# A change to a kernel

A Trainium2 kernel in raw Bass. Each change is traced through the code before it is run; then its result is given, and at the end why.

## The inputs

The reference program's inputs, by name, type and shape:

~~~text
x: float32 [8, 256, 256]
ctx_2048: float32 [8, 64, 256]
mask_BxS2_bk0: bool [8, 64]
L0_attn_A_factors: float32 [5, 2, 2]
L0_attn_W_b_rank: float32 [256, 64]
L0_attn_W_b_state: float32 [64, 32]
L0_attn_W_c_rank: float32 [32, 64]
L0_attn_W_c_model: float32 [64, 256]
L0_attn_D_vec: float32 [256]
L0_ffn_gate_w: float32 [1024, 256]
L0_ffn_gate_b: float32 [1024]
L0_ffn_val_w: float32 [1024, 256]
L0_ffn_val_b: float32 [1024]
L0_ffn_out_w: float32 [256, 1024]
L0_ffn_out_b: float32 [256]
L1_attn_W_in: float32 [256, 768]
L1_attn_b_in: float32 [768]
L1_attn_W_out: float32 [256, 256]
L1_attn_b_out: float32 [256]
L1_xattn_wq: float32 [256, 2048]
L1_xattn_wk: float32 [256, 512]
L1_xattn_wv: float32 [256, 512]
L1_xattn_wo: float32 [2048, 256]
L1_xattn_wk_ctx: float32 [256, 512]
L1_xattn_wv_ctx: float32 [256, 512]
L1_xattn_q_norm_w: float32 [128]
L1_xattn_k_norm_w: float32 [128]
L1_ffn_weight: float32 [256, 256]
L1_ffn_scale: float32 [256]
L1_ffn_expert_masks: float32 [32, 256, 256]
L1_ffn_router_w: float32 [32, 256]
~~~

## The kernel

This version passes the check below. Parts that the changes do not touch are left out, as marked.

~~~python
import numpy as np
import concourse.bass as bass
from concourse import mybir
from contextlib import ExitStack
B, S, D = 8, 256, 256
P = 128
J, C = S // P, D // P
T = 64
R, NS = 64, 32
LV = 5
HID = 1024
HC = HID // P
NH, DH = 16, 16
XH, XG, XD = 16, 4, 128
GH = XH // XG
# ... lines 16 to 32 left out
MIX, CROSS, FFN, SELF, HYBRID, MOE = range(6)
def decoder_kernel(nc, I, out, rows, results):
# ... lines 35 to 37 left out
    with ExitStack() as ctx:
# ... lines 39 to 73 left out
        wq = sb("wq", [P, C, XH * XD])
# ... lines 75 to 78 left out
        wo = sb("wo", [P, XH, D])
# ... lines 80 to 119 left out
        PS = ctx.enter_context(nc.psum_tensor("PS", [P, 8, 512], F32))
        def bank(n, k=1):
# ... lines 122 to 132 left out
        s_x = sem("s_x")
# ... lines 134 to 157 left out
        e_q, e_qs, e_qb, e_qa, e_qv, e_rq, e_qf, e_qt, e_qc, e_s, e_mx, e_nm, e_e, e_ri, \
            e_p, e_t, e_pta, e_ptd, e_pv, e_oc, e_y, e_yf = (
                sem(n) for n in ("e_q", "e_qs", "e_qb", "e_qa", "e_qv", "e_rq",
                                 "e_qf", "e_qt", "e_qc", "e_s", "e_mx", "e_nm", "e_e", "e_ri", "e_p",
                                 "e_t", "e_pta", "e_ptd", "e_pv", "e_oc", "e_y", "e_yf"))
        f_l, f_lg, f_m, f_i, f_if, f_oh, f_nm, f_e, f_row = (
            sem(n) for n in ("f_l", "f_lg", "f_m", "f_i", "f_if", "f_oh", "f_nm", "f_e", "f_row"))
# ... lines 165 to 205 left out
        def after(eng, s, value):
            if type(value) is not int or value > 0:
# ... lines 208 to 213 left out
        ternaries = cut(0, (3 * C * HID,), BF, early)
        wstage = EW[:, :, :].rearrange("p e n -> p (e n)").bitcast(F32)[:, 0:3 * C * HID]
        spare = EW[:, :, :].rearrange("p e n -> p (e n)").bitcast(F32)
        mring = cut(0, (4, C * D), F32, spare); ering = cut(2048, (4, C * D), BF, spare)
        experts_dram = results.rearrange("(e p) d -> e p d", p=P).bitcast(BF)
        bSC = cut(5120, (J, T)); bP = cut(5248, (J, T)); bPT = cut(5376, (S,))
        junk = cut(0, (C * HID // B,))
        b_nm = small[:, 0:2]; b_sum = small[:, 2:4]; b_ri = small[:, 4:6]; b_rv = small[:, 6:8]
        cXQ = cut(0, (J, D)); cR = cut(512, (J, P)); cXT = cut(768, (C, S), BF); cRT = cut(1024, (S,), BF)
        cHS = cut(1152, (HID,)); cH = cut(2176, (2, HID)); cHR = cut(4224, (HID,)); cHT = cut(5248, (HC, P), BF)
        c_gx = small[:, 8:10]; c_sx = small[:, 12:14]; c_hm = small[:, 22:23]; c_sh = small[:, 24:26]; c_so = small[:, 26:28]
        c_neg = small[:, 448:450]; c_off = small[:, 450:452]
        c_rb = small[:, 452:456].bitcast(BF)[:, 0:6].rearrange("p (j i) -> p j i", j=J)
        c_r1 = small[:, 456:458]; c_r2 = small[:, 458:460]
        c_cur = small[:, 460:468].rearrange("p (a k) -> p a k", a=2)
        g_row = small[:, 468:500]; g_any = small[:, 500:501]; g_low = small[:, 501:502]; g_last = small[:, 502:503]
        g_half = small[:, 504:506]; g_both = small[:, 506:508]; g_unit = small[:, 508:509]
        dQ = cut(0, (2, 2, S)); dK = cut(1024, (2, 2, 2, S)); dP = cut(3072, (2, 4, 3 * P))
        dV = cut(6400, (2, J, NH, 2 * DH)); dY = cut(6912, (J, D), F32, spare)
        dPT = cut(0, (2, 4, 3 * P), F32, early); dOT = cut(3072, (C, S), F32, early); dR = cut(3584, (S,), F32, early)
        d_ones = cut(7424, (2, 2 * DH), F32, spare); d_mask = cut(7488, (P,), BF, spare)
        d_neg = small[:, 32:48].rearrange("p (a j r) -> p a j r", a=2, j=2)
        d_half = small[:, 48:50]; d_bq = small[:, 50:52]
        eKR = cut(0, (3, 512), F32, early2); eKB = cut(1536, (2, 512), F32, early2)
        eKF = cut(2560, (3, 512), F32, early2)
        eP = cut(0, (4, 1152)); ePT = cut(4608, (1280,))
        eQA = cut(5888, (2, 512)); eQB = cut(6912, (2, 512)); eQT = cut(7936, (512,))
        eKT = cut(3072, (2, XG, KEYS), F32, spare)
        eXT = cut(5632, (2, C, T + S), F32, spare)
        flat_in = w_in[:, :, :].rearrange("p c n -> p (c n)")
        eVB = [flat_in[:, 0:512], cut(6912, (512,), F32, spare)]
        eVA = [flat_in[:, 512:1024], cut(7424, (512,), F32, spare)]
        eVC = [flat_in[:, 1024:1536], w_out[:, :, :].rearrange("p c n -> p (c n)")]
        eVD = [cut(0, (512,), F32, spare), cut(512, (512,), F32, spare)]
        eSQ = mask[:, :, :].rearrange("p b t -> p (b t)")
        eOT = cut(0, (XH, S), F32, early)
        e_ks = small[:, 112:124].rearrange("p (a b) -> p a b", a=3)
        e_kp = small[:, 124:136].rearrange("p (a b) -> p a b", a=3)
        e_rks = small[:, 136:148].rearrange("p (a b) -> p a b", a=3)
        e_q2 = small[:, 148:156].rearrange("p (a b) -> p a b", a=2)
        e_q3 = small[:, 440:448].rearrange("p (a b) -> p a b", a=2)
        e_rqs = small[:, 432:440].rearrange("p (a b) -> p a b", a=2)
        e_max = small[:, 164:168]
        e_neg = small[:, 168:176].rearrange("p (a b) -> p a b", a=2)
        e_sum = small[:, 176:184].rearrange("p (a b) -> p a b", a=2)
        e_inv = small[:, 184:188]
        sIN = cut(0, (RING, 2, D))
        sXH = cut(2048, (RING, 2, C * P), BF); sXM = cut(3072, (RING, 2, C * P), BF)
        sXL = cut(4096, (RING, 2, C * P), BF); sR = cut(5120, (RING, 2 * C * P))
        fOH = cut(7168, (TOK, NE), BF); fSLOT = cut(0, (TOK, NE))
        before = cut(7424, (P,), BF); onesb = cut(7488, (P,), BF)
        lower = cut(7552, (NE,)); upto = cut(7584, (NE,)); tilesB = cut(7616, (P,)); past = cut(7744, (TILES,))
        fLG = cut(7808, (J, NE)); fE = cut(7872, (J, NE)); fBASE = cut(7936, (NE,))
        zeros = cosT[:, :, :].rearrange("p j d -> p (j d)")
        sY = cut(0, (RING, QT, D), F32, early)[0:HT]
        fROW = cut(0, (TOK, D), F32, early2)
        fBACK = cut(0, (TOK, D))
        f_m8 = small[:, 192:208].rearrange("p (a b) -> p a b", a=2)
        f_i8 = small[:, 208:224].bitcast(U32).rearrange("p (a b) -> p a b", a=2)
        f_if_ = small[:, 224:226]; f_neg = small[:, 226:228]
        f_sm = small[:, 232:248]; f_w = small[:, 248:264]
        f_slot = small[:, 264:280]; f_slotu = small[:, 280:296].bitcast(U32)
        f_tiles = small[0:NE, 296:297]; f_incl = small[0:NE, 297:298]
        f_ex = small[0:1, 304:304 + TILES]; f_exu = small[0:1, 368:368 + TILES].bitcast(U32)
        mark = {}
        @block.vector
        def _(dve):
            count = [0]
            def const(ins, name=None):
                count[0] += 1
                ins.then_inc(s_c, 1)
                dve.wait_ge(s_c, count[0])
                if name:
                    mark[name] = count[0]
            def ln_stats(phase, b):
                n = phase * B + b
                if phase == MIX:
                    dve.wait_ge(s_lx, 16)
                else:
                    dve.wait_ge(s_x, n - B + 1)
                if phase == FFN:
                    after(dve, c_ap, b)
                for j in range(J):
                    last = dve.bn_stats(st[:, j, :], tokens(b, j))
                last.then_inc(s_bn, 1)
                held(dve, s_bn, n + 1)
                for j in range(J):
                    last = dve.bn_aggr(mv[:, j, :], st[:, j, :])
                last.then_inc(s_mv, 1)
            def tokens(b, j):
                return X[:, ds(b, 1), j, :].rearrange("p a d -> p (a d)")
            def batch(b):
                return X[:, ds(b, 1), :, :].rearrange("p a j d -> p (a j) d")
            def ln_apply(phase, b):
                n = phase * B + b
                dve.wait_ge(s_rs, n + 1)
                dve.wait_ge(s_xtp, n)
                for j in range(J):
                    last = dve.tensor_scalar(XN[:, j, :], tokens(b, j), mv[:, j, 0:1], rstd[:, j:j + 1],
                                             ALU.subtract, ALU.mult)
                last.then_inc(s_xn, 1)
            def prepare(b, par):
                dve.wait_ge(c_ap, b + 1)
                dve.tensor_reduce(c_gx, XN[:, :, :], AX.X, ALU.max, apply_absolute_value=True).then_inc(c_q, 1)
                dve.wait_ge(c_q, 3 * b + 1)
                dve.tensor_scalar(c_gx, c_gx, 1e-5, 1.0 / 127, ALU.max, ALU.mult).then_inc(c_q, 1)
                dve.wait_ge(c_q, 3 * b + 2)
                dve.wait_ge(s_xn, FFN * B + b)
                dve.wait_ge(c_r, b + 1)
                for k in range(2):
                    dve.tensor_scalar(c_cur[:, par, 2 * k:2 * k + 2], c_gx, gam[:, k:k + 1], None, ALU.mult)
                dve.reciprocal(c_sx, c_gx).then_inc(c_q, 1)
            def bias_rows():
                dve.wait_ge(s_l2, 16 * 5)
                const(dve.tensor_reduce(g_row, ident[:, :].rearrange("p (q k) -> p k q", q=4), AX.X, ALU.add))
                const(dve.tensor_reduce(g_half, ident[:, :].rearrange("p (h k) -> p h k", h=2), AX.X, ALU.add))
                const(dve.tensor_tensor(g_both, g_half, rgam[:, 0:2], ALU.mult))
                dve.tensor_reduce(g_any, g_row[:, 0:9], AX.X, ALU.add)
                dve.tensor_reduce(g_low, g_row[:, 3:9], AX.X, ALU.add, negate=True)
                dve.tensor_reduce(g_last, g_row[:, 6:9], AX.X, ALU.add, negate=True)
                const(dve.tensor_reduce(g_unit, g_both, AX.X, ALU.add))
                const(dve.tensor_scalar(biasF, biasF, g_unit, None, ALU.mult))
                const(dve.tensor_copy(biasV, biasF))
                const(dve.scalar_tensor_tensor(biasF, biasV, g_low, biasF, ALU.mult, ALU.add))
                const(dve.tensor_copy(biasV, biasF))
                const(dve.scalar_tensor_tensor(biasF, biasV, g_last, biasF, ALU.mult, ALU.add))
                const(dve.tensor_scalar(biasB, biasF, g_any, None, ALU.mult), "bias")
            def ternary(dst, src, scale):
                const(dve.tensor_scalar(src, src, scale, MAGIC, ALU.mult, ALU.add))
# ... lines 343 to 346 left out
            for lv in range(LV):
                v = [fly[:, k, :].rearrange("r (a i c) -> r a i c", i=2, c=2 ** (LV - 1 - lv))
                     for k in (lv % 2, (lv + 1) % 2)]
                for o in range(2):
                    f = 4 * lv + o
                    const(dve.tensor_scalar(v[1][:, :, o, :], v[0][:, :, 0, :], factors[:, f:f + 1], None, ALU.mult))
                    const(dve.scalar_tensor_tensor(v[1][:, :, o, :], v[0][:, :, 1, :], factors[:, f + 2:f + 3],
                                                   v[1][:, :, o, :], ALU.mult, ALU.add), "fly")
# ... lines 355 to 360 left out
            for c in range(C):
                const(dve.tensor_copy(mix[:, c, :], PS[:, 3 + c, 0:D]))
                const(dve.scalar_tensor_tensor(mix[:, c, c * P:(c + 1) * P], ident[:, :], dvec[:, c:c + 1],
                                               PS[:, 3 + c, c * P:(c + 1) * P], ALU.mult, ALU.add), "mix")
# ... lines 365 to 368 left out
            def mixer(b, nxt):
# ... lines 370 to 372 left out
                dve.tensor_tensor(batch(b), batch(b), bank(1).rearrange("p (j d) -> p j d", j=J), ALU.add)\
                    .then_inc(s_x, 1)
            over_batches(dve, MIX, mixer)
            dve.wait_ge(s_abs, 3 * B)
            const(dve.tensor_reduce(wsum[:, :], wpart[:, :, :], AX.X, ALU.add), "wsum")
# ... lines 378 to 380 left out
            def clip(b, k):
# ... lines 382 to 385 left out
                dve.tensor_scalar(w, w, -1.0, MAGIC, ALU.max, ALU.add).then_inc(s_clip, 1)
            def read_out(b):
                dve.wait_ge(b_o2, b + 1)
                dve.tensor_tensor(batch(b), batch(b), bank(3).rearrange("p (j d) -> p j d", j=J), ALU.add)\
                    .then_inc(s_x, 1)
            def cross(b):
                last = type(b) is int and b == B - 1
# ... lines 393 to 395 left out
                dve.scalar_tensor_tensor(bSC, PS[:, 1, 0:J * T].rearrange("p (j t) -> p j t", j=J),
                                         1.0 / 16, bc(mbias[:, ds(b, 1), :], [P, J, T]),
                                         ALU.mult, ALU.add).then_inc(b_c, 1)
                dve.wait_ge(b_c, b + 1)
                dve.tensor_reduce(b_nm, bSC, AX.X, ALU.max, negate=True).then_inc(b_m, 1)
                if type(b) is not int or b > 0:
                    read_out(b - 1)
                if not last:
                    ln_stats(*((FFN, 0) if type(b) is int and b == B - 2 else (CROSS, b + 2)))
# ... lines 405 to 440 left out
            def narrow(b, j, at=7):
# ... lines 442 to 444 left out
                dve.scalar_tensor_tensor(tokens(b, j), PS[:, at, 0:D], c_so[:, j:j + 1], tokens(b, j), ALU.mult, ALU.add)\
                    .then_inc(s_x if j else c_y, 1)
            def ffn(b, par, left):
                for j in range(J):
# ... lines 449 to 456 left out
                    elif type(b) is not int or b > 0:
# ... lines 458 to 469 left out
            def self_keys(b, par):
                dve.wait_ge(d_pk, b + 1)
                for e in range(2):
                    for m in range(2):
                        last = dve.tensor_scalar(dK[:, par, e, m, :], PS[:, 7, m * S:(m + 1) * S],
                                                 bqk[:, 2 + m:3 + m], d_half[:, e:e + 1], ALU.add, ALU.mult)
                last.then_inc(d_k, 1)
            def self_values(b, par):
# ... lines 478 to 481 left out
                for e in range(2):
                    last = dve.tensor_tensor(dst[:, :, :, e, e, :], src[:, :, :, e, :],
                                             bc(bias[:, :, e, :].unsqueeze(1), [P, J, NH // 2, DH]), ALU.add)
# ... lines 485 to 492 left out
            def self_finish(b):
                dve.wait_ge(d_y, b + 1)
                dve.wait_ge(s_x, SELF * B + b)
                dve.tensor_tensor(dY, bank(7).rearrange("p (j d) -> p j d", j=J),
                                  bc(b_o[:, :].unsqueeze(1), [P, J, D]), ALU.add).then_inc(d_yb, 1)
                dve.wait_ge(d_yb, b + 1)
                dve.tensor_tensor(batch(b), batch(b), dY, ALU.add).then_inc(s_x, 1)
# ... lines 500 to 504 left out
            def square_key(b, k):
                at = rows_of(k)
                dve.wait_ge(e_sq, 3 * b + k + 1)
                dve.tensor_reduce(e_ks[at, k, :], eKF[at, k, :].rearrange("p (g d) -> p g d", g=XG),
                                  AX.X, ALU.add).then_inc(e_ssq, 1)
            def turn_key(b, k):
# ... lines 511 to 517 left out
                else:
# ... lines 519 to 527 left out
                    dve.tensor_tensor(eKF[:, k, :], eKF[:, k, :], eKB[:, k - 1, :], ALU.add).then_inc(e_ka, 1)
# ... lines 529 to 539 left out
            def self_attention(b, par, nxt):
                former = type(b) is not int or b > 0
                more = nxt[0] == SELF
                for i in range(4):
# ... lines 544 to 552 left out
                    if i == 0:
                        if former:
# ... lines 555 to 557 left out
                    if i == 2:
                        if former:
# ... lines 560 to 562 left out
                    if i == 3 and former:
                        self_finish(b - 1)
                    if i >= 1 or former:
                        self_turned(u - 1, (i - 1) % 4)
                    if i == 3 and not former:
# ... lines 568 to 571 left out
                        for k in range(3):
                            turn_key(0, k)
            const(dve.tensor_reduce(d_half, hmask[:, :].rearrange("p (a e) -> p e a", e=2), AX.X, ALU.add))
            const(dve.tensor_scalar(d_bq, bqk[:, 0:2], 0.25, None, ALU.mult))
            const(dve.tensor_copy(d_mask, causal[:, 0, 0:P]), "self")
            self_keys(0, 0)
            over_pairs(dve, SELF, self_attention)
            self_normalise(B - 1, 0)
            self_turned(4 * B - 1, 3)
            self_normalise(B - 1, 1)
            self_finish(B - 1)
            def rotate_query(v, i):
                j = i // XG
                dve.wait_ge(e_qs, v + 1)
                after(dve, e_qt, v - 1)
                dve.tensor_tensor(eQA[:, i % 2, :].rearrange("p (g d) -> p g d", g=GH),
                                  PS[:, 1, :].rearrange("p (g d) -> p g d", g=GH),
                                  bc(cosq[:, j, :].unsqueeze(1), [P, GH, XD]), ALU.mult)
                q = PS[:, 1, :].rearrange("p (g u v) -> p g u v", g=GH, u=2)
                qb = eQB[:, i % 2, :].rearrange("p (g u v) -> p g u v", g=GH, u=2)
                for h in range(2):
                    last = dve.tensor_tensor(qb[:, :, h, :], q[:, :, 1 - h, :],
                                             bc(sinq[:, j, 64 * h:64 * h + 64].unsqueeze(1), [P, GH, 64]), ALU.mult)
                last.then_inc(e_qa, 1)
            def finish_query(v, i):
                dve.wait_ge(e_qa, v + 1)
                dve.tensor_tensor(eQA[:, i % 2, :], eQA[:, i % 2, :], eQB[:, i % 2, :], ALU.add).then_inc(e_qb, 1)
                dve.wait_ge(e_qb, v + 1)
                dve.wait_ge(e_rq, v + 1)
                q = eQA[:, i % 2, :].rearrange("p (g d) -> p g d", g=GH)
                dve.tensor_tensor(q, q, bc(e_rqs[:, i % 2, :].unsqueeze(2), [P, GH, XD]), ALU.mult).then_inc(e_qf, 1)
            def probs(i, t):
                j = i // XG
                return eP[:, i % 4, STARTS[j][t]:STARTS[j][t] + WIDTHS[j][t]]
            def masked_max(v, i, tiles):
                j = i // XG
                after(dve, e_nm, v)
                after(dve, e_t, v - 3)
                for t in tiles:
                    n = WIDTHS[j][t]
                    at = 352 if t == GH - 1 else 288 + QB * (2 - t % 2) - n
                    held(dve, e_s, GH * v + t + 1)
                    dve.tensor_tensor_reduce(probs(i, t), PS[:, 3 + t % 2, 0:n], kmask[:, at:at + n],
                                             1.0, LOWEST, ALU.add, ALU.max, e_max[:, t:t + 1]).then_inc(e_mx, 1)
                if GH - 1 not in tiles:
                    return
                dve.wait_ge(e_mx, GH * v + GH)
                dve.tensor_scalar(e_neg[:, i % 2, :], e_max, -1.0, None, ALU.mult).then_inc(e_nm, 1)
            def normalise(v, i):
                dve.wait_ge(e_e, v + 1)
                dve.reciprocal(e_inv, e_sum[:, i % 2, :]).then_inc(e_ri, 1)
                dve.wait_ge(e_ri, v + 1)
                for t in range(GH):
                    last = dve.tensor_scalar(probs(i, t), probs(i, t), e_inv[:, t:t + 1], None, ALU.mult)
                last.then_inc(e_p, 1)
            def turned_probs(v, i):
                dve.wait_ge(e_t, v + 1)
                after(dve, e_pv, v)
                if i >= XG:
                    dve.tensor_copy(ePT[:, 512:1024], PS[:, 6, :])
                dve.tensor_copy(ePT[0:HALF, 1024:1024 + P], PS[0:HALF, 6 + i // XG, 0:P])
# ... lines 633 to 639 stand in the diff
                for i in range(8):
                    u = 8 * b + i
                    further = [i + k < 8 or nxt[0] == HYBRID for k in range(4)]
                    if i >= 2 or former:
                        turned_probs(u - 2, (i - 2) % 8)
                    if further[1]:
                        masked_max(u + 1, (i + 1) % 8, (0, 1))
                    if further[2]:
                        finish_query(u + 2, (i + 2) % 8)
                    normalise(u, i)
                    if i == 0:
                        ln_stats(*nxt)
                    if i == 1:
                        ln_apply(*nxt)
                    if 2 <= i <= 4 and nxt[0] == HYBRID:
                        square_key(nxt[1], i - 2)
                    if i == 4:
                        if nxt[0] == HYBRID:
                            turn_key(nxt[1], 0)
                            turn_key(nxt[1], 1)
                        if former:
                            hybrid_finish(b - 1, 1)
                    if i == 5 and nxt[0] == HYBRID:
                        turn_key(nxt[1], 2)
                    if i == 7:
                        hybrid_finish(b, 0)
                    if further[1]:
                        masked_max(u + 1, (i + 1) % 8, (2, 3))
                    if further[3]:
                        rotate_query(u + 3, (i + 3) % 8)
            dve.wait_ge(s_x, HYBRID * B)
            const(dve.memset(ePT[0:HALF, 1024 + P:1280], 0.0))
            const(dve.memset(ePT[HALF:P, 1024:1024 + P], 0.0), "blocks")
            for v in range(3):
                rotate_query(v, v)
                if v < 2:
                    finish_query(v, v)
            masked_max(0, 0, (0, 1))
            masked_max(0, 0, (2, 3))
            over_pairs(dve, HYBRID, hybrid)
            for i in (6, 7):
                turned_probs(8 * B - 8 + i, i)
            hybrid_finish(B - 1, 1)
            ln_stats(MOE, 1)
            dve.wait_ge(s_x, MOE * B)
            dve.wait_ge(s_cleared, 16)
            const(dve.tensor_scalar(before, causal[:, 0, 0:P], 0.0, None, ALU.is_lt))
            const(dve.tensor_copy(onesb, ones[:, :]))
            const(dve.tensor_scalar(lower[0:NE, :], causal[0:NE, 0, 0:NE], 0.0, None, ALU.is_lt))
            const(dve.tensor_tensor(upto[0:NE, :], lower[0:NE, :], ident[0:NE, 0:NE], ALU.add), "routing")
            def route(b):
                if type(b) is not int or b + 1 < B:
                    dve.wait_ge(f_row, b + 1)
                    ln_apply(MOE, b + 1)
                dve.wait_ge(f_e, b)
                dve.wait_ge(f_l, b + 1)
                dve.tensor_copy(fLG, PS[:, 7, 0:J * NE].rearrange("p (j e) -> p j e", j=J)).then_inc(f_lg, 1)
                if type(b) is not int or b + 2 < B:
                    ln_stats(MOE, b + 2)
                held(dve, f_lg, b + 1)
                for j in range(J):
# ... lines 701 to 721 left out
            const(dve.tensor_scalar(f_tiles, PS[0:NE, 2, 0:1], 1.0 / HT, 0.5 - 0.5 / HT, ALU.mult, ALU.add))
            const(dve.tensor_scalar(f_tiles, f_tiles, MAGIC, None, ALU.add))
# ... lines 724 to 730 left out
            const(dve.tensor_tensor(fSLOT, PS[:, 1, :].rearrange("p (i e) -> p i e", e=NE),
                                    bc(fBASE.unsqueeze(1), [P, TOK, NE]), ALU.add))
            const(dve.tensor_tensor(fSLOT, fSLOT, fOH, ALU.mult))
            const(dve.tensor_reduce(f_slot, fSLOT, AX.X, ALU.add))
# ... lines 735 to 750 left out
            def experts(n):
                for k in range(RING):
# ... lines 753 to 756 left out
                    elif type(n) is not int or n > 0:
# ... lines 758 to 761 left out
            for b in range(B):
                for j in range(J):
# ... lines 764 to 766 left out
                    last = dve.scalar_tensor_tensor(X[:, b, j, :], fBACK[:, i, :], f_w[:, i:i + 1], X[:, b, j, :],
                                                    ALU.mult, ALU.add)
                last.then_inc(s_x, 1)
        @block.sync
        def _(sp):
# ... lines 772 to 798 left out
            for dst, name in ((wq, "wq"), (wk, "wk"), (wv, "wv"), (wkc, "wkc"), (wvc, "wvc"), (wo, "wo"),
# ... lines 800 to 827 left out
            over_pairs(sp, HYBRID, doubled)
            sp.wait_ge(s_x, MOE * B)
# ... lines 830 to 844 left out
            with sp.Fori(0, B) as b:
                sp.wait_ge(s_x, MOE * B + b + 1)
# ... lines 847 to 850 left out
        def _(pool):
# ... lines 852 to 860 left out
            def rstds(phase, b):
                n = phase * B + b
                held(pool, s_mv, n + 1)
                pool.tensor_scalar(ve[:, :], mv[:, :, 1], LN_EPS, None, ALU.add).then_inc(s_ve, 1)
# ... lines 865 to 890 left out
            def out_bias(b):
                pool.wait_ge(c_ap, b + 1)
                pool.tensor_tensor(X[:, ds(b, 1), :, :].rearrange("p a j d -> p (a j) d"),
                                   X[:, ds(b, 1), :, :].rearrange("p a j d -> p (a j) d"),
                                   bc(ffo_b[:, :].unsqueeze(1), [P, J, D]), ALU.add).then_inc(c_xb, 1)
# ... lines 896 to 904 left out
            pool.wait_ge(s_x, CROSS * B)
# ... lines 906 to 938 left out
            def key_scales(b, k):
                at = rows_of(k)
                held(pool, e_ssq, 3 * b + k + 1)
                pool.tensor_scalar(e_kp[at, k, :], e_ks[at, k, :], RMS_EPS * XD, None, ALU.add).then_inc(e_ve, 1)
                pool.wait_ge(e_ve, 3 * b + k + 1)
                pool.tensor_tensor(e_rks[at, k, :], e_kp[at, k, :], halves[at, 0:XG], ALU.pow).then_inc(e_rk, 1)
            def query_scales(v, i):
                after(pool, e_qf, v - 1)
                held(pool, e_qs, v + 1)
                pool.tensor_scalar(e_q3[:, i % 2, :], e_q2[:, i % 2, :], RMS_EPS * XD, None, ALU.add).then_inc(e_qv, 1)
                pool.wait_ge(e_qv, v + 1)
                pool.tensor_tensor(e_rqs[:, i % 2, :], e_q3[:, i % 2, :], halves[:, 0:GH], ALU.pow).then_inc(e_rq, 1)
            def hybrid(b, par, nxt):
                more = nxt[0] == HYBRID
# ... lines 953 to 974 left out
            over_pairs(pool, HYBRID, hybrid)
# ... lines 976 to 997 left out
        def _(act):
            def turned_copy(b, par, at):
                act.wait_ge(s_xtp, HYBRID * B + b + 1)
# ... lines 1001 to 1083 left out
            def ffn(b, par, left):
                for j in range(J):
                    if j == 1:
                        evict(b, 0)
                    elif type(b) is not int or b > 0:
# ... lines 1089 to 1135 left out
            def self_attention(b, par, nxt):
                former = type(b) is not int or b > 0
                more = nxt[0] == SELF
                for i in range(4):
                    u = 4 * b + i
                    if i >= 1 or former:
# ... lines 1142 to 1191 left out
            def outputs(b, i):
                j, g = i // XG, i % XG
                act.wait_ge(e_pv, 8 * b + i + 1)
                if g == 0:
                    after(act, e_y, J * b + (j - 1))
                act.activation(eOT[:, GH * g:GH * g + GH, j * P:(j + 1) * P].rearrange("p h (t q) -> p h t q", t=4),
# ... lines 1198 to 1205 left out
            def hybrid(b, par, nxt):
                former = type(b) is not int or b > 0
                more = nxt[0] == HYBRID
                for i in range(8):
                    u = 8 * b + i
                    further = [i + k < 8 or more for k in range(4)]
                    if i >= 2 or former:
# ... lines 1213 to 1232 left out
                    elif former:
# ... lines 1234 to 1251 left out
            over_pairs(act, HYBRID, hybrid)
# ... lines 1253 to 1274 left out
            def parts(n):
                for k in range(RING):
# ... lines 1277 to 1284 left out
                    elif type(n) is not int or n > 0:
# ... lines 1286 to 1290 left out
        def _(pe):
            def product(dst, lhs, rhs, first=True, last=True):
                return pe.matmul(dst, lhs, rhs, start=first, stop=last)
# ... lines 1294 to 1315 left out
            product(PS[0:NS, 1, 0:D], fly[:, LV % 2, :], wbrT[:, :])
            product(PS[0:NS, 2, 0:D], wcrT[:, :], wcm[:, :]).then_inc(s_pp, 1)
            pe.wait_ge(s_c, mark["folds"])
            for c in range(C):
                last = product(PS[:, 3 + c, 0:D], b_fold[:, c * P:(c + 1) * P], c_fold[:, :])
# ... lines 1321 to 1323 left out
            def mixer(b, nxt):
                pe.wait_ge(s_xt, b + 1)
                pe.wait_ge(s_x, b)
                for j in range(J):
                    for c in range(C):
                        last = product(PS[:, 1, j * D:(j + 1) * D], XT[:, c, j * P:(j + 1) * P], mix[:, c, :],
# ... lines 1330 to 1334 left out
            product(PS[:, 7, 0:3], ones[:, :], wsum[:, :]).then_inc(s_ps, 1)
            def cross_scores(b):
                pe.wait_ge(s_xt, CROSS * B + b + 1)
                pe.wait_ge(b_c, b)
                for j in range(J):
                    for c in range(C):
                        last = product(PS[:, 1, j * T:(j + 1) * T], XT[:, c, j * P:(j + 1) * P],
                                       ctxT[:, c, ds(b, 1), :].rearrange("p a t -> p (a t)"), c == 0, c == C - 1)
                last.then_inc(b_s, 1)
            def cross(b, nxt):
# ... lines 1345 to 1352 left out
                pe.wait_ge(s_x, CROSS * B + b)
                for j in range(J):
                    last = product(PS[:, 3, j * D:(j + 1) * D], bPT[0:T, j * P:(j + 1) * P],
# ... lines 1356 to 1359 left out
            pe.wait_ge(s_x, CROSS * B)
            cross_scores(0)
            over_batches(pe, CROSS, cross)
            def project(b, part, done):
                pe.wait_ge(s_xt, SELF * B + b + 1)
                for m in range(2):
                    for c in range(C):
                        last = product(PS[:, 7, m * S:(m + 1) * S], w_in[:, c, (2 * part + m) * P:(2 * part + m + 1) * P],
                                       XT[:, c, :], c == 0, c == C - 1)
                last.then_inc(done, 1)
            def project_values(b):
                pe.wait_ge(s_xt, SELF * B + b + 1)
                for j in range(J):
                    for c in range(C):
                        last = product(PS[:, 7, j * D:(j + 1) * D], XT[:, c, j * P:(j + 1) * P],
                                       w_in[:, c, 2 * D:3 * D], c == 0, c == C - 1)
                last.then_inc(d_pl, 1)
            def widen(first, weights, group, j):
                for n in range(2):
                    for c in range(C):
                        product(PS[:, first + n, :], cXT[:, c, j * P:(j + 1) * P], weights[:, c, 512 * n:512 * n + 512],
                                c == 0, False)
                for n in range(2):
                    rows = slice(32 * (group + n), 32 * (group + n) + 32)
                    last = product(PS[:, first + n, :], cRT[rows, j * P:(j + 1) * P], biasB[rows, :], False, True)
# ... lines 1385 to 1403 left out
            def down(b, j, at=7):
# ... lines 1405 to 1407 left out
                elif type(b) is not int or b > 0:
                    pe.wait_ge(s_x, FFN * B + b)
                for m in range(HC):
                    last = product(PS[:, at, 0:D], cHT[:, m, :], outT[:, m, :], m == 0, m == HC - 1)
                last.then_inc(c_o, 1)
            def ffn(b, par, left):
                for j in range(J):
# ... lines 1415 to 1420 left out
                    elif type(b) is not int or b > 0:
# ... lines 1422 to 1432 left out
            pe.wait_ge(s_x, FFN * B)
# ... lines 1434 to 1442 left out
            def project_out(b):
                pe.wait_ge(d_o, 2 * b + 2)
                for j in range(J):
                    for c in range(C):
                        last = product(PS[:, 7, j * D:(j + 1) * D], dOT[:, c, j * P:(j + 1) * P], w_out[:, c, :],
                                       c == 0, c == C - 1)
                last.then_inc(d_y, 1)
            def keys(b, par, k, at=2):
                if k:
                    pe.wait_ge(s_xt, HYBRID * B + b + 1)
                else:
                    pe.wait_ge(e_ct, b + 1)
                for c in range(C):
                    if k:
                        last = product(PS[:, at, :], eXT[:, par, c, T + (k - 1) * P:T + k * P], wk[:, c, :],
                                       c == 0, c == C - 1)
                    else:
                        product(PS[T:P, at, :], eCT[:, c, :], wvc[:, c, :], c == 0, c == C - 1)
                        last = product(PS[0:T, at, :], eCT[:, c, :], wkc[:, c, :], c == 0, c == C - 1)
# ... lines 1462 to 1469 left out
            def self_scores(b, i, par):
# ... lines 1471 to 1475 left out
                for at, n, j in ((0, P, 0), (P, 2 * P, 1)):
                    for r in range(4):
                        rows = slice(2 * DH * r, 2 * DH * (r + 1))
                        product(PS[:, r, at:at + n], dQ[rows, par, m, j * P:(j + 1) * P], dK[rows, par, e, m, 0:n],
                                j == 0, False)
                for r in range(4):
                    last = product(PS[:, r, :].rearrange("p (j n) -> p j n", j=2)[:, :, 0:P], identb[:, :],
# ... lines 1483 to 1493 left out
            def self_outputs(b, i, par):
                u, m, e = 4 * b + i, i // 2, i % 2
                pe.wait_ge(d_pd, 2 * u + 2)
                pe.wait_ge(d_pt, 2 * u + 2)
                if i == 0:
                    pe.wait_ge(d_vv, b + 1)
                if e == 0:
                    after(pe, d_o, 2 * b + m)
                for summed in range(2):
                    for k in range(2):
                        for r in range(4):
                            weights = d_ones[:, e, :] if summed else dV[:, par, k, 8 * m + 2 * r + e, :]
                            last = product(PS[2 * DH * r:2 * DH * (r + 1), 6, summed * S + k * P:(summed + 1) * S], weights,
                                           dPT[:, i % 2, r, 2 * P * k:2 * P + P * k], e + k + summed == 0, e + k + summed == 3)
                last.then_inc(d_pv, 1)
            def self_attention(b, par, nxt):
                former = type(b) is not int or b > 0
                more = nxt[0] == SELF
                for i in range(4):
                    u = 4 * b + i
                    self_scores(b, i, par)
                    if i >= 1 or former:
                        self_turn(u - 1, (i - 1) % 4, 0)
                        self_turn(u - 1, (i - 1) % 4, 1)
                    if i == 0:
                        after(pe, d_yb, b - 1)
                        project_values(b)
                    if i == 1:
                        pe.wait_ge(d_vv, b + 1)
                        xt_turn(*nxt, 7)
                    if i == 2 and more:
                        pe.wait_ge(d_q, b + 2)
                        project(nxt[1], 1, d_pk)
                    if i == 2 and not more:
                        pe.wait_ge(e_kr, 1)
                        keys(0, 0, 1, 7)
                    if i == 3 and former:
                        if more:
                            pe.wait_ge(d_k, b + 2)
                        else:
                            pe.wait_ge(e_kr, 3)
                        project_out(b - 1)
                    if i >= 1 or former:
                        self_turn(u - 1, (i - 1) % 4, 2)
                        self_turn(u - 1, (i - 1) % 4, 3)
                    if i == 1 and more:
                        project(nxt[1], 0, d_pq)
                    if i == 1 and not more:
                        pe.wait_ge(s_xt, HYBRID * B + 1)
                        keys(0, 0, 0, 7)
                    if i == 2 and not more:
                        pe.wait_ge(e_kr, 2)
                        keys(0, 0, 2, 7)
                    if i >= 2:
                        self_outputs(b, i - 2, par)
                    elif former:
                        self_outputs(b - 1, i + 2, 1 - par)
            pe.wait_ge(s_x, SELF * B)
            pe.wait_ge(d_zero, 5)
            over_pairs(pe, SELF, self_attention)
            for r in range(4):
                self_turn(4 * B - 1, 3, r)
            self_outputs(B - 1, 2, 1)
# ... lines 1557 to 1567 stand in the diff
                last.then_inc(e_v, 1)
            def raw_query(v, i, par):
                j, g = i // XG, i % XG
                after(pe, e_qa, v)
                for c in range(C):
                    last = product(PS[:, 1, :], eXT[:, par, c, T + j * P:T + (j + 1) * P],
                                   wq[:, c, 512 * g:512 * g + 512], c == 0, c == C - 1)
                last.then_inc(e_q, 1)
            def turn_query(v, i):
                pe.wait_ge(e_qf, v + 1)
                for h in range(GH):
                    last = pe.transpose(PS[:, 2, h * P:(h + 1) * P], eQA[:, i % 2, h * XD:(h + 1) * XD], ident[:, :])
                last.then_inc(e_qt, 1)
            def scores(v, i, par, tiles):
                j, g = i // XG, i % XG
                pe.wait_ge(e_qc, v + 1)
                for t in tiles:
                    after(pe, e_mx, GH * v + t - 1)
                    full = WIDTHS[j][0]
                    if t == GH - 1:
                        product(PS[:, 4, 0:HALF], eQT[:, t * P:(t + 1) * P], eKT[:, par, g, full:full + HALF])
                        product(PS[:, 4, HALF:HALF + full], eQT[:, t * P:(t + 1) * P], eKT[:, par, g, 0:full]).then_inc(e_s, 1)
                    else:
                        product(PS[:, 3 + t % 2, 0:WIDTHS[j][t]], eQT[:, t * P:(t + 1) * P],
                                eKT[:, par, g, 0:WIDTHS[j][t]]).then_inc(e_s, 1)
            def turn_probs(v, i):
                j = i // XG
                pe.wait_ge(e_p, v + 1)
                full = WIDTHS[j][0] // P
                for t in range(GH):
                    for k in range(full):
                        at = STARTS[j][t] + k * P + (HALF if t == GH - 1 else 0)
                        pe.transpose(PS[:, 5 + k, t * P:(t + 1) * P], eP[:, i % 4, at:at + P], ident[:, :])
                ends = STARTS[j][2] + P * full
                pe.transpose(PS[:, 5 + full, 0:P], eP[:, i % 4, ends:ends + P], ident[:, :]).then_inc(e_t, 1)
            def outputs(v, i, par):
                j, g = i // XG, i % XG
                at = slice(g * XD, (g + 1) * XD)
                pe.wait_ge(e_pta, v + 1)
                after(pe, e_oc, v)
                product(PS[:, 0, :], eVA[par][:, at], ePT[:, 0:512], True, False)
                pe.wait_ge(e_ptd, v + 1)
                if j == 1:
                    product(PS[:, 0, :], eVB[par][:, at], ePT[:, 512:1024], False, False)
                ends = eVC[par] if j else eVD[par]
                product(PS[:, 0, 256:512], ends[:, at], ePT[:, 1024:1280], False, True).then_inc(e_pv, 1)
            def hybrid(b, par, nxt):
                former = type(b) is not int or b > 0
                more = nxt[0] == HYBRID
                for i in range(8):
                    u = 8 * b + i
                    further = [i + k < 8 or more for k in range(4)]
                    pars = [par if i + k < 8 else 1 - par for k in range(4)]
                    if further[1]:
                        scores(u + 1, (i + 1) % 8, pars[1], (0, 1))
                    if i < 7:
                        pe.wait_ge(e_qc, u + 2)
                    if i == 0:
                        values(b, par, 0)
                    if i == 2:
                        xt_turn(*nxt, 2)
                    if i == 3 and more:
                        keys(nxt[1], 1 - par, 2)
                    if i == 5 and more:
                        turn_keys(nxt[1], 0)
                    if i == 6 and more:
                        turn_keys(nxt[1], 2)
                    if further[3]:
                        raw_query(u + 3, (i + 3) % 8, pars[3])
                    if i == 2:
                        pe.wait_ge(s_twice, 48 * b + 48)
                    if i >= 2:
                        outputs(u - 2, i - 2, par)
                    elif former:
                        outputs(u - 2, i + 6, 1 - par)
                    if i == 0:
                        pe.wait_ge(e_vr, 2 * b + 1)
                        values(b, par, 1)
                    if i == 1 and more:
# ... lines 1647 to 1654 stand in the diff
                    if i == 7:
                        hybrid_out(b, 0)
                    if further[1]:
                        scores(u + 1, (i + 1) % 8, pars[1], (2, 3))
                    if further[2]:
                        if i == 0:
                            pe.wait_ge(e_vr, 2 * b + 2)
                        if i == 1 and more:
                            pe.wait_ge(e_kr, 3 * b + 4)
                        if i == 2 and more:
                            pe.wait_ge(e_kr, 3 * b + 5)
                        if i == 2 and not more:
# ... lines 1667 to 1674 stand in the diff
                            pe.wait_ge(e_kc, 3 * b + 6)
# ... lines 1676 to 1681 stand in the diff
            for k in range(3):
                turn_keys(0, k, (0, 3, 2)[k])
            raw_query(1, 1, 0)
            pe.wait_ge(s_x, HYBRID * B)
            pe.wait_ge(e_kc, 3)
            turn_query(0, 0)
            scores(0, 0, 0, (0, 1))
            raw_query(2, 2, 0)
            scores(0, 0, 0, (2, 3))
            turn_query(1, 1)
            pe.wait_ge(s_c, mark["blocks"])
            over_pairs(pe, HYBRID, hybrid)
            outputs(8 * B - 2, 6, 1)
            turn_probs(8 * B - 1, 7)
            outputs(8 * B - 1, 7, 1)
            pe.wait_ge(e_yf, B)
            hybrid_out(B - 1, 1)
            def route(b, nxt):
                pe.wait_ge(s_xt, MOE * B + b + 1)
                pe.wait_ge(f_lg, b)
                for j in range(J):
                    for c in range(C):
                        last = product(PS[:, 7, j * NE:(j + 1) * NE], XT[:, c, j * P:(j + 1) * P], rwT[:, c, :],
                                       c == 0, c == C - 1)
                last.then_inc(f_l, 1)
                if nxt[0] == MOE:
                    xt_turn(*nxt)
            over_batches(pe, MOE, route)
            pe.wait_ge(s_c, mark["routing"])
            pe.wait_ge(f_oh, B)
            for i in range(TOK):
                last = product(PS[0:NE, 2, 0:1], fOH[:, i, :], onesb[:, 0:1], i == 0, i == TOK - 1)
            last.then_inc(f_count, 1)
            product(PS[:, 1, :], before, fOH.rearrange("p i e -> p (i e)"), True, False)
            for i in range(TOK - 1):
                last = product(PS[:, 1, (i + 1) * NE:].rearrange("p (i e) -> p i e", e=NE), onesb,
                               bc(fOH[:, i:i + 1, :], [P, TOK - 1 - i, NE]), False, i == TOK - 2)
            last.then_inc(f_rank, 1)
            pe.wait_ge(s_c, mark["tiles"])
            product(PS[:, 3, 0:NE], tilesB[0:NE, :], lower[0:NE, :])
            product(PS[0:NE, 4, 0:1], upto[0:NE, :], f_tiles).then_inc(f_base, 1)
            pe.wait_ge(s_c, mark["past"])
            product(PS[:, 5, 0:TILES], ones[0:NE, :], past[0:NE, :]).then_inc(f_tex, 1)
            pe.wait_ge(s_c, mark["experts"])
            pe.wait_ge(s_ew, 64)
            registers = [pe.alloc_register(f"expert{t}") for t in range(QT)]
            def apply(k, u):
                pe.load(registers, f_exu[0:1, ds(QT * u, QT)])
                expert = [bass.RuntimeValue.of_register_unchecked(r, min_val=0, max_val=NE - 1) for r in registers]
                after(pe, f_yo, u - 1)
                held(pe, f_xl, u + 1)
                for t in range(QT):
                    for m, part in enumerate((sXH, sXM, sXL)):
                        for c in range(C):
                            last = product(PS[0:HT, 4 + 2 * (k % 2) + t // 2, t % 2 * D:(t % 2 + 1) * D],
                                           part[:, k, t // 2, c * P + t % 2 * HT:c * P + t % 2 * HT + HT],
                                           EW[:, ds(expert[t], 1), c * D:(c + 1) * D].rearrange("p a d -> p (a d)"),
                                           m == 0 and c == 0, m == 2 and c == C - 1)
                last.then_inc(f_y, 1)
            def experts(n):
                for k in range(RING):
                    u = RING * n + k
# ... lines 1744 to 1752 left out
                    elif type(n) is not int or n > 0:
# ... lines 1754 to 1757 left out
def kernel(**inputs):
# ... lines 1759 to 1772 left out
    arrays = {
# ... lines 1774 to 1785 left out
        "wkc": f["L1_xattn_wk_ctx"], "wvc": f["L1_xattn_wv_ctx"], "wo": f["L1_xattn_wo"],
# ... lines 1787 to 1805 left out
~~~

## The check

Each version is built for the chip and then run in the instruction-level simulator with its race detector on. The run must end, and the outputs must be finite and agree with the reference within bounds. A version can fail by a data race, a semaphore race, a deadlock, NaN or inf, wrong values, a read of memory that it has not written, or a refusal by the build. The simulator fills memory that was never written with NaN and refuses most reads of bytes that still belong to an earlier tile. The race detector takes semaphore waits and drains, with what follows from them, as order. Queue order serves between TensorE's matmuls and transposes, except in the row-tile case below; on another engine it does not order a compute instruction's write after an earlier compute instruction's read, whatever the distance. It also counts as data races, when nothing orders them, two engines on one PSUM bank and 32-partition quadrant, reads included; two matmuls from different row tiles of one tiling mode into one bank and quadrant; and two Pool instructions in which different Q7 cores both read or both write the same 16 partitions, the cores being counted from each operand's start partition. A wait on an engine's compute instruction covers its earlier compute instructions. Most reads of SBUF or PSUM bytes last written under another tensor's name are refused, padding included.

## Change 1, to the kernel above

~~~diff
--- before.py
+++ after.py
@@ -633,7 +633,7 @@
                 dve.tensor_copy(ePT[HALF:P, 1024 + P:1280], PS[HALF:P, 6 + i // XG, 0:P]).then_inc(e_ptd, 1)
             def hybrid_finish(b, j):
                 dve.wait_ge(e_y, J * b + j + 1)
-                dve.tensor_tensor(tokens(b, j), tokens(b, j), PS[:, 2, 0:D], ALU.add)\
+                dve.tensor_tensor(tokens(b, j), tokens(b, j), PS[:, 7 if j else 2, 0:D], ALU.add)\
                     .then_inc(s_x if j else e_yf, 1)
             def hybrid(b, par, nxt):
                 former = type(b) is not int or b > 0
@@ -1557,11 +1557,13 @@
             self_outputs(B - 1, 3, 1)
             pe.wait_ge(d_yb, B - 1)
             project_out(B - 1)
-            def hybrid_out(b, j):
+            def hybrid_out(b, j, heads=range(XH)):
                 pe.wait_ge(e_oc, 8 * b + XG * (j + 1))
-                for h in range(XH):
-                    last = product(PS[:, 2, 0:D], eOT[:, h, j * P:(j + 1) * P], wo[:, h, :], h == 0, h == XH - 1)
-                last.then_inc(e_y, 1)
+                for h in heads:
+                    last = product(PS[:, 7 if j else 2, 0:D], eOT[:, h, j * P:(j + 1) * P], wo[:, h, :],
+                                   h == 0, h == XH - 1)
+                if heads[-1] == XH - 1:
+                    last.then_inc(e_y, 1)
             def values(b, par, k):
                 for c in range(C):
                     last = product(PS[:, 2, :], eXT[:, par, c, k * P:(k + 1) * P], wv[:, c, :], c == 0, c == C - 1)
@@ -1647,8 +1649,10 @@
                         keys(nxt[1], 1 - par, 0)
                     if i == 2 and more:
                         keys(nxt[1], 1 - par, 1)
+                    if i == 3 and former:
+                        hybrid_out(b - 1, 1, range(XH // 2))
                     if i == 4 and former:
-                        hybrid_out(b - 1, 1)
+                        hybrid_out(b - 1, 1, range(XH // 2, XH))
                     if i == 5 and more:
                         pe.wait_ge(e_kc, 3 * b + 4)
                         turn_keys(nxt[1], 1)
@@ -1667,8 +1671,6 @@
                             pe.wait_ge(s_xt, MOE * B + 1)
                         if i == 3 and more:
                             pe.wait_ge(e_kr, 3 * b + 6)
-                        if i == 4 and former:
-                            pe.wait_ge(s_x, HYBRID * B + b)
                         if i == 5 and more:
                             pe.wait_ge(e_kc, 3 * b + 5)
                         if i == 6 and more:
@@ -1676,6 +1678,8 @@
                         if i == 7:
                             pe.wait_ge(e_yf, b + 1)
                         turn_query(u + 2, (i + 2) % 8)
+                    if i == 5 and former:
+                        pe.wait_ge(s_x, HYBRID * B + b)
                     if i >= 1 or former:
                         turn_probs(u - 1, (i - 1) % 8)
             raw_query(0, 0, 0)
~~~

### Trace

1. The hunks, in diff order.
 - DVE `hybrid_finish`: the j=1 half reads `PS[:, 7, 0:256]` instead of bank 2. The j=0 half stays on bank 2. Increments are unchanged (`s_x` for j=1, `e_yf` for j=0).
 - PE `hybrid_out`: gains a `heads` argument. Bank is 7 for j=1. `e_y` is incremented only when the last head is 15.
 - PE trip i=3 gains heads 0..7 of `hybrid_out(b - 1, 1, ...)`, and trip i=4 keeps heads 8..15.
 - PE trip i=4 loses `wait_ge(s_x, HYBRID * B + b)` before `turn_query`.
 - PE trip i=5 gains the same wait before `turn_probs(u - 1, 4)`.
 - The unedited tail call `hybrid_out(B - 1, 1)` now also targets bank 7.

2. Split accumulation. Trip 3 issues h=0..7 with start at h==0 and no stop. Trip 4 issues h=8..15 with stop at 15, `heads[-1]` is 15, and `e_y` is raised once. Does `last` exist in both calls? The loop body sets it. Is another group started in bank 7 between them? In between stand the rest of trip 3 (`scores` on banks 3/4, `turn_query` on bank 2, `turn_probs(u-1, 2)`) and the front of trip 4 (`scores` on banks 3/4, `raw_query` on bank 1, `outputs` on bank 0). `turn_probs` for j=0 has `full = WIDTHS[0][0] // P`. DVE `turned_probs` reads the end block from bank `6 + i // XG`, so full is 1 for j=0 and 2 for j=1, giving banks 5, 6 and 5, 6, 7. Head 2 touches 5 and 6, and so does head 3 at the end of trip 4. A `first_mm` clears bits only in its own bank, so bank 7's partial sum survives.

3. Bank 7 before the first half. The previous writer is `turn_probs(8b-1, 7)` at trip 0, and its DVE reader is `turned_probs(8b-1)` with `e_ptd`. PE at trip 1 runs `outputs(8b-1, ...)`, which has `pe.wait_ge(e_ptd, v + 1)`, that is 8b. The trip 3 matmul comes after that wait.

4. Input `eOT` at trip 3. `pe.wait_ge(e_oc, 8 * b + XG * (j + 1))` with batch b-1 and j=1 asks for 8b. ACT reaches that after copying `outputs(8b-1)`, issued by PE at trip 1. No later PE work is needed, so the earlier wait makes no cycle. ACT rewrites the j=1 half at head 4 of b only after `e_y` reaches 2b, raised by the second half at trip 4. Head 4's `outputs` is issued at trip 6.

5. Bank 7 after the second half inside the loop. The next writer is `turn_probs(8b+4, 4)` at trip 5. Just before it stands `pe.wait_ge(s_x, HYBRID * B + b)`, met when DVE's `hybrid_finish(b-1, 1)` completes. DVE does that in its trip 4, needing `e_y` = 2b from PE trip 4. The unread `turn_key` lines aside, its printed needs there (such as `e_e`, and `e_qs` of head 6 from PE trip 3) come from before PE's trip 5 wait. No cycle shows.

6. The removed wait at trip 4. It protected bank 2 from `turn_query(u+2, 6)` while DVE read it. Does bank 2 have another reader? Trip 3's `turn_query` output is drained by the copy signalled in `e_qc`, and trip 4 has `if i < 7: pe.wait_ge(e_qc, u + 2)`. The key products of trip 3 are covered by `e_kr >= 3b + 6` at trip 3. The j=1 result is no longer in bank 2, so the removal costs nothing there. At trip 7, `e_yf` still guards the j=0 result.

7. The tail. PE issues `outputs(8B-1, 7, 1)`, whose `e_ptd` wait of 8B covers the DVE read of bank 7 for head 7. Then come `e_yf >= B` and `hybrid_out(B - 1, 1)` into `PS[:, 7, 0:256]`, raising `e_y` to 2B = 16. DVE then reads those columns in `hybrid_finish(B - 1, 1)`, raising `s_x` to MOE*B.

8. What does PE write next? `over_batches(pe, MOE, route)` follows directly. `route(0)` runs `pe.wait_ge(s_xt, MOE * B + b + 1)`, i.e. MOE*B+1, then `pe.wait_ge(f_lg, b)` with 0, which is vacuous. It then writes `PS[:, 7, j * NE:(j + 1) * NE]` with start. Could `s_xt` imply the DVE read? Batch 0's MOE transposes were issued by `xt_turn(*nxt, 2)` at trip 2 of the last hybrid batch, and PE already waited on `s_xt` = MOE*B+1 in that trip (`i == 2 and not more`). That value predates `hybrid_out(B-1, 1)`, so it says nothing about the read. `f_lg` 0 orders nothing, and `e_yf` = B belongs to the j=0 half. No `s_x >= MOE * B` wait is printed on PE, though DVE and SP have one.

9. Could `over_batches` hide one? Its body is left out. The PE stream writes such phase waits outside the helper (`pe.wait_ge(s_x, CROSS * B)`, `SELF * B`), and MOE has none. In the old version this was sound: the j=1 result stood in bank 2, while bank 7's last reader was covered by `e_ptd`.

10. Consequence. PE's matmuls of `route(0)` follow immediately on the queue, with DVE's `tensor_tensor` on bank 7 still waiting for `e_y`. Both cover all 128 partitions and overlap in columns 0:2·NE, and even disjoint columns of one bank and quadrant conflict: the Trainium skill's PSUM page says semaphore-guard by bank × quadrant, since PE write against VectorE read collides. The logits could also overwrite part of the residual update, but the missing order is met first.

11. Weighing. The in-loop moves close (steps 2 to 6). The tail leaves PE's `route(0)` write and DVE's `hybrid_finish(B-1, 1)` read of bank 7 with no wait between them on every schedule. Forecast: a data race on PSUM bank 7 at the change from the hybrid phase to MOE. Wrong values rank second.

Verdict before the run: it fails with a data race (chance of passing: 4 in 100).

### Result

The version failed with a data race.

~~~text
PsumBankConflict: PSUM bank conflict (core 0): DVE READ(PS) and the earlier PE WRITE(PS) both use PSUM bank 7, partitions 0-31, and nothing orders them: the earlier instruction is PE instruction #3901 and engine DVE is only synchronized with PE instructions through #3897.
Prior Instruction I-10284 :  PE Matmult out=[dt.float32@PS_set+3616:[[4096, 128], [1, 32]]] in=[dt.float32@rwT_set+32:[[64, 128], [1, 32]], dt.float32@XT_set+384:[[512, 128], [1, 128]]] start_tensor_calc=False stop_tensor_calc=True tile_size=(128, 128) tile_position=(0, 0)  update:S[f_l]++1
Current Instruction I-3125 : DVE TensorTensor wait:S[e_y]>=16 out=[dt.float32@X_set+3840:[[4096, 128], [1, 256]]] in=[dt.float32@X_set+3840:[[4096, 128], [1, 256]], dt.float32@PS_set+3584:[[4096, 128], [1, 256]]] op=AluOpType.add  update:S[s_x]++1
~~~

## Trying a fix

Step 8 found this. `I-10284` is the fourth product of `route(0)`, PE #3901, raising `f_l`; `I-3125` is `hybrid_finish(B - 1, 1)` at `e_y` 16, ordered only through PE #3897. PE lacks a wait for `s_x` at `MOE * B` before `route`.

~~~diff
--- before.py
+++ after.py
@@ -1711,4 +1711,5 @@
                 if nxt[0] == MOE:
                     xt_turn(*nxt)
+            pe.wait_ge(s_x, MOE * B)
             over_batches(pe, MOE, route)
             pe.wait_ge(s_c, mark["routing"])
~~~

DVE raises `s_x` to 40, which is `MOE * B`, with its read of bank 7, so `route(0)` now writes after it. The wait makes no cycle: DVE's last two `turned_probs` and `hybrid_finish` need only PE work queued before it, ending with `e_y` 16. Later `s_x` increments depend on the routing. A hidden fault in the left-out MOE lines is the remaining risk, and a small one. A pass is expected. Chance of passing: 94 in 100.

The patched version passed the check.

The run confirms the cure in the simulator; the patched version was not run on a chip. The added wait supplies the missing order and keeps the whole change, bank 7 and the split accumulation included. It gives up starting `route(0)` on PE before DVE's last `hybrid_finish`. The moved in-loop `s_x` wait was not tested alone.

## Why change 1 failed

Two engines that touch one PSUM bank and quadrant must be ordered, as the check and the Trainium skill's PSUM page both say. Before the change the `e_ptd` wait in `outputs` covered bank 7's last reader, while the last result stood in bank 2. On a chip two such accesses that overlap in time raise `PSUM_COLLISION` and can spoil the read, and `route(0)` could also overwrite columns that DVE has yet to read (not run).

The trace in hindsight. Step 8 decided it, and the message names that pair of accesses. The recounts in steps 3, 4 and 7 hold. Step 9 rested on the left-out body of `over_batches`; the message settles that no ordering wait is hidden there. Step 5 set aside unread `turn_key` lines; the patched version keeps the split accumulation and the moved `s_x` wait and ends its run, which settles that doubt for the simulator. The possible overwrite in step 10 is removed by the same repair, since `route(0)` now writes after the read.

To carry over. When a result moves to another PSUM bank, check that the next writer of the new bank, in the loop and after its tail, is ordered after the read of the result; a wait met before the result was produced does not order that read.
